# A change to a kernel

A Trainium2 kernel in raw Bass. Each change is traced through the code before it is run; then its result is given, and at the end why.

## The inputs

From the reference program:

~~~python
kernel_name = 'mk_conv_preact_d2_conv_nhwc192_42a537'
~~~

The reference program's inputs, by name, type and shape:

~~~text
x: float32 [4, 32, 32, 192]
L0_conv_W_in: float32 [192, 768]
L0_conv_conv_w: float32 [384, 1, 3, 3]
L0_conv_conv_b: float32 [384]
L0_conv_W_x: float32 [384, 44]
L0_conv_W_dt: float32 [12, 384]
L0_conv_b_dt: float32 [384]
L0_conv_A_log: float32 [384, 16]
L0_conv_D_param: float32 [384]
L0_conv_W_out: float32 [384, 192]
L0_conv_gamma: float32 [384]
L0_conv_beta: float32 [384]
L1_conv_W_in: float32 [192, 384]
L1_conv_b_in: float32 [384]
L1_conv_conv_w: float32 [384, 1, 3, 3]
L1_conv_ln_g: float32 [384]
L1_conv_ln_b: float32 [384]
L1_conv_W_out: float32 [384, 192]
L1_conv_b_out: float32 [192]
~~~

## The kernel

This version passes the check below. Parts that the changes do not touch are left out, as marked.

~~~python
from contextlib import ExitStack
import concourse.bass as bass
from concourse import mybir
F32 = mybir.dt.float32
I32 = mybir.dt.int32
ALU = mybir.AluOpType
ACT = mybir.ActivationFunctionType
AX = mybir.AxisListType
NB, HH, WW, DM = 4, 32, 32, 192
DI, NS, RK = 384, 16, 12
PX = HH * WW
NPOS = NB * PX
P = 128
CT = DI // P
MP, MT = 96, DM // 96
NX = 512
HP, WP = HH + 2, WW + 2
XD = RK + 2 * NS
GN_EPS, LN_EPS = 1e-5, 1e-5
DECAY, GAIN = 0.6, 0.4
TC = 32
NDIR = 4
SEG = NDIR * NB
SW = TC + 2
FORWARD, BY_ROW = (0, 1), (0, 2)
SETUP = 7
GUARD = 1e-12
HALF_LOG_GUARD = 13.815510557964274
CHUNK_GROUP = 4
SQRT, EXP_AND_LN, SILU = 3, 6, 18
DEAD = -104.0
class Names:
    pass
INNER = {"conv_w0": CT * 9, "conv_w1": CT * 9, "w_x": CT * XD, "a_log": CT * NS, "w_out0": CT * DM, "w_out1": CT * DM,
         "conv_b0": CT, "b_dt": CT, "d_skip": CT, "gamma0": CT, "beta0": CT, "b_in1": CT, "gamma1": CT, "beta1": CT,
         "ident": P}
MODEL = {"w_in0": MT * 2 * DI, "w_in1": MT * DI, "b_out1": MT, "group_avg": MP}
def unpack(packed, columns):
    parts, at = {}, 0
    for name, n in columns.items():
        tiles = 1 if name in ("ident", "group_avg") else CT if columns is INNER else MT
        part = packed[:, at:at + n]
        parts[name] = part if tiles == 1 or n == tiles else part.rearrange("p (t n) -> p t n", t=tiles)
        at += n
    return parts
def settle(eng, semaphore, count):
    eng.wait_ge(semaphore, 1)
    eng.wait_ge(semaphore, count)
def after(eng, semaphore, count):
    if not isinstance(count, int) or count > 0:
        eng.wait_ge(semaphore, count)
def wait_carriers(nc, t, spare):
    places = iter(range(spare.shape[-1]))
    def free_place():
        place = next(places)
        return spare[:, place:place + 1]
    one = t.gn_eps[0:1, 0:1]
    return (lambda: nc.vector.memset(free_place(), 0.0),
            lambda: nc.scalar.activation(free_place(), one, ACT.Copy),
# ... lines 60 to 66 stand in the diff
    with ExitStack() as ctx:
        sem = lambda what: ctx.enter_context(nc.semaphore(f"c_{what}"))
        sb = lambda what, shape: ctx.enter_context(nc.sbuf_tensor(f"c_{what}", shape, F32))
        psum = lambda what, shape: ctx.enter_context(nc.psum_tensor(f"c_{what}", shape, F32))
        pad = [sb(f"pad{c}", [P, HP, WP]) for c in range(CT)]
        diag = sb("diag", [P, len(TAPS), P])
        stats, channel, group_mean = sb("stats", [MP, MT, 2, 6]), sb("channel", [MP, MT, 2]), sb("group_mean", [MP, MT])
        spread, std, rstd, offset = (sb(what, [MP, MT]) for what in ("spread", "std", "rstd", "offset"))
        spare = sb("spare", [1, 32])
        ring, conv_ps, group_ps = psum("ring", [P, RING, NX]), psum("conv", [P, 2, ROWS, WW]), psum("group", [MP, MT])
        borders, diags, stats_done, channel_done = sem("borders"), sem("diags"), sem("stats_done"), sem("channel_done")
        group_mean_ready, group_steps, group_var_ready, std_ready, offset_steps, normed = (
            sem("group_mean_ready"), sem("group_steps"), sem("group_var_ready"), sem("std_ready"), sem("offset_steps"), sem("normed"))
        ring_ready, ring_read, conv_ready, finished = sem("ring_ready"), sem("ring_read"), sem("conv_ready"), sem("finished")
        taps_done = [sem(f"taps_done{c}") for c in VEC]
        block = ctx.enter_context(nc.Block())
        carry_waits_dve, carry_waits_act, carry_waits_pool = wait_carriers(nc, t, spare)
        inner_loaded, model_loaded, w_dt_loaded = sems.params
        cols = lambda half: slice(half * NX, (half + 1) * NX)
        item = lambda b, c, half: ITEMS * b + 2 * ORDER.index(c) + half
        @block.sync
        def _(sp):
            for b in range(NB):
                sp.dma_start(x[:, :, b, :], d["x"].rearrange("(k p) (b n) -> p k b n", p=MP, b=NB)[:, :, b, :]
                             ).then_inc(sems.x_in[b], 16)
        @block.gpsimd
        def _(pool):
# ... lines 94 to 100 stand in the diff
                pool.tensor_scalar(diag[:, k, :], t.ident[:, :], t.conv_w0[:, TEN, k:k + 1], None, ALU.mult).then_inc(diags, 1)
            pool.tensor_scalar(t.conv_w1, t.conv_w1, GAIN / 4 * (1 - DECAY ** 2), 1.0, ALU.mult, ALU.mult).then_inc(sems.fills, 1)
            pool.wait_ge(sems.fills, 4)
        @block.tensor
        def _(pe):
            def group_means(b):
                pe.wait_ge(channel_done, MT * (b + 1))
                after(pe, std_ready, b)
                pe.matmul(group_ps[:, :], t.group_avg, channel[:, :, 0], start=True, stop=True).then_inc(group_mean_ready, 1)
            def group_variances(b):
                pe.wait_ge(group_steps, 4 * b + 4)
                pe.matmul(group_ps[:, :], t.group_avg, spread[:, :], start=True, stop=True).then_inc(group_var_ready, 1)
            def project(b):
                pe.wait_ge(normed, MT * (b + 1))
                for c in ORDER:
                    for half in range(2):
                        place = item(0, c, half) % RING
                        after(pe, ring_read, item(b, c, half) - RING + 1)
                        for k in range(MT):
                            last = pe.matmul(ring[:, place, :], t.w_in0[:, k, c * P:(c + 1) * P], x[:, k, b, cols(half)],
                                             start=(k == 0), stop=(k == MT - 1))
                        last.then_inc(ring_ready, 1)
            def convolve(b, half):
# ... lines 124 to 129 stand in the diff
                                     start=(k == 0), stop=(k == len(TAPS) - 1))
                last.then_inc(conv_ready, 1)
            def turn(b, ahead):
                project(b)
                if ahead is not None:
                    group_means(ahead)
                convolve(b, 0)
                if ahead is not None:
                    group_variances(ahead)
                convolve(b, 1)
# ... lines 140 to 146 stand in the diff
            turn(NB - 1, None)
        @block.vector
        def _(dve):
            def channel_statistics(b):
                if isinstance(b, int) and b:
                    dve.wait_ge(group_steps, 4 * b)
                for k in range(MT):
                    for half in range(2):
                        dve.bn_stats(stats[:, k, half, :], x[:, k, b, cols(half)]).then_inc(stats_done, 1)
                dve.wait_ge(stats_done, 2 * MT * (b + 1))
                carry_waits_dve()
                for k in range(MT):
                    dve.bn_aggr(channel[:, k, :], stats[:, k, :, :]).then_inc(channel_done, 1)
            def group_spread(b):
                dve.wait_ge(group_mean_ready, b + 1)
                dve.tensor_copy(group_mean[:, :], group_ps[:, :]).then_inc(group_steps, 1)
                dve.wait_ge(group_steps, 4 * b + 1)
                dve.tensor_tensor(spread[:, :], channel[:, :, 0], group_mean[:, :], ALU.subtract).then_inc(group_steps, 1)
                dve.wait_ge(group_steps, 4 * b + 2)
                dve.tensor_tensor(spread[:, :], spread[:, :], spread[:, :], ALU.mult).then_inc(group_steps, 1)
                dve.wait_ge(group_steps, 4 * b + 3)
                dve.tensor_tensor(spread[:, :], spread[:, :], channel[:, :, 1], ALU.add).then_inc(group_steps, 1)
            def group_rstds(b):
                dve.wait_ge(std_ready, b + 1)
                after(dve, normed, MT * b)
                carry_waits_dve()
                dve.reciprocal(rstd[:, :], std[:, :]).then_inc(offset_steps, 1)
                dve.wait_ge(offset_steps, 2 * b + 1)
                dve.scalar_tensor_tensor(offset[:, :], group_mean[:, :], -1.0, rstd[:, :], ALU.mult, ALU.mult).then_inc(offset_steps, 1)
                for kept, value in ((t.gn_mean, group_mean), (t.gn_rstd, rstd)):
                    dve.tensor_copy(kept[:, :, bass.ds(b, 1)], value[:, :, None])
            def convolve(b, c, taps):
                if taps.start == 0:
                    dve.wait_ge(ring_read, item(b, c, 1) + 1)
                for k in taps:
                    (i, j) = TAPS[k]
                    window, out = pad[c][:, i:i + HH, j:j + WW], dst[:, b, c, :, :]
                    if k:
                        dve.wait_ge(taps_done[c], b * len(TAPS) + k)
                        dve.scalar_tensor_tensor(out, window, t.conv_w0[:, c, k:k + 1], out, ALU.mult, ALU.add
                                                 ).then_inc(taps_done[c], 1)
                    else:
                        dve.tensor_scalar(out, window, t.conv_w0[:, c, k:k + 1], t.conv_b0[:, c:c + 1], ALU.mult, ALU.add
                                          ).then_inc(taps_done[c], 1)
            def turn(b, ahead):
                convolve(b, 0, range(0, 1))
                if ahead is not None:
                    channel_statistics(ahead)
                convolve(b, 0, range(1, 5))
                if ahead is not None:
                    group_spread(ahead)
                convolve(b, 0, range(5, 9))
                convolve(b, 1, range(0, 2))
                if ahead is not None:
                    group_rstds(ahead)
                convolve(b, 1, range(2, 9))
            dve.wait_ge(sems.x_in[0], 16)
            channel_statistics(0)
            group_spread(0)
            group_rstds(0)
            dve.wait_ge(inner_loaded, 16)
            dve.wait_ge(sems.x_in[1], 16)
            turn(0, 1)
            for b in range(2, NB):
                dve.wait_ge(sems.x_in[b], 16)
            with dve.Fori(1, NB - 1) as b:
                turn(b, b + 1)
            turn(NB - 1, None)
        @block.scalar
        def _(act):
            def load_tables(which):
                act.add_instruction(mybir.InstLoadActFuncSet(name=nc.get_next_instruction_name(), act_func_set_id=which))
            def group_stds(b):
                load_tables(SQRT)
                act.wait_ge(group_var_ready, b + 1)
                act.activation(std[:, :], group_ps[:, :], ACT.Sqrt, bias=t.gn_eps[0:MP, :]).then_inc(std_ready, 1)
                load_tables(SILU)
            def normalise(b):
                act.wait_ge(offset_steps, 2 * b + 2)
                carry_waits_act()
                for k in range(MT):
                    act.activation(x[:, k, b, :], x[:, k, b, :], ACT.Identity, bias=offset[:, k:k + 1], scale=rstd[:, k:k + 1]
                                   ).then_inc(normed, 1)
            def pad_image(b, c):
                for half in range(2):
                    place = item(0, c, half) % RING
                    act.wait_ge(ring_ready, item(b, c, half) + 1)
                    if half == 0:
                        if c == TEN:
                            after(act, conv_ready, 2 * b)
                        else:
                            after(act, taps_done[c], b * len(TAPS))
                    act.activation(pad[c][:, 1 + half * ROWS:1 + (half + 1) * ROWS, 1:1 + WW],
                                   ring[:, place, :].rearrange("p (h w) -> p h w", w=WW), ACT.Copy).then_inc(ring_read, 1)
            def finish(b, c):
                out = dst[:, b, c, :, :]
                if c == TEN:
                    act.wait_ge(conv_ready, 2 * b + 2)
                    carry_waits_act()
                    act.activation(out, conv_ps[:, :, :, :].rearrange("p a h w -> p (a h) w"), ACT.Silu, bias=t.conv_b0[:, c:c + 1]
                                   ).then_inc(finished, 1)
                else:
                    act.wait_ge(taps_done[c], (b + 1) * len(TAPS))
                    carry_waits_act()
                    act.activation(out, out, ACT.Silu)
            def turn(b, ahead):
                if ahead is not None:
                    group_stds(ahead)
                finish(b, 0)
                if ahead is not None:
# ... lines 257 to 264 stand in the diff
            for place, name, loaded in ((t.model_params, "model_params", model_loaded), (t.inner_params, "inner_params", inner_loaded),
                                        (t.w_dt, "w_dt", w_dt_loaded)):
                act.dma_start(place[:, :], d[name]).then_inc(loaded, 16)
# ... lines 268 to 275 stand in the diff
                turn(b, b + 1)
            turn(NB - 1, None)
            act.wait_ge(w_dt_loaded, 16)
def selective_scans(nc, t, u, y):
    with ExitStack() as ctx:
        sem = lambda what: ctx.enter_context(nc.semaphore(f"ssm_{what}"))
        sb = lambda what, shape, dt=F32: ctx.enter_context(nc.sbuf_tensor(f"ssm_{what}", shape, dt))
        a_neg = sb("a_neg", [P, CT, NS])
        a_half = sb("a_half", [P, CT, NS])
        a_slow = sb("a_slow", [P, 2, CT])
        d_skip4 = sb("d_skip4", [P, CT])
        half_ident = sb("half_ident", [P, P])
        seg_mask = sb("seg_mask", [P, SEG, SW])
        carry = sb("carry", [P, NS, CT, SEG])
        xd = sb("xd", [XD, SEG * TC])
        dt = sb("dt", [P, CT, SEG, SW])
        cum = sb("cum", [P, CT, SEG, SW])
        dtu = sb("dtu", [P, CT, SEG, TC])
        gate = sb("gate", [P, CT, SEG, TC])
        decay = sb("decay", [P, CT, SEG, SW])
        drive = sb("drive", [P, CT, SEG, SW])
        h = sb("h", [P, CT, SEG, SW])
        hc = sb("hc", [P, CT, SEG, TC])
        min_cum = sb("min_cum", [P, CT])
        slowest = sb("slowest", [P, 2, CT])
        score = sb("score", [P, 2])
        top = sb("top", [1, 2])
        spare = sb("spare", [1, 2])
        flags = sb("flags", [1, 2], I32)
        ps_y = ctx.enter_context(nc.psum_tensor("ssm_ps_y", [P, CT, SEG, TC], F32))
        ps_bc = ctx.enter_context(nc.psum_tensor("ssm_ps_bc", [P, 2, 2, SEG, TC], F32))
        ps_x = ctx.enter_context(nc.psum_tensor("ssm_ps_x", [P, SEG * TC], F32))
        y_init, setup, a_exp, a_steps = sem("y_init"), sem("setup"), sem("a_exp"), sem("a_steps")
        xdbl_ready, xd_copied, pre_ready = sem("xdbl_ready"), sem("xd_copied"), sem("pre_ready")
        abs_done, exp_done, ln_done = sem("abs_done"), sem("exp_done"), sem("ln_done")
        dt_steps, dt_ready, cum_ready, dtu_ready = sem("dt_steps"), sem("dt_ready"), sem("cum_ready"), sem("dtu_ready")
        score_steps, score_ready, score_rows = sem("score_steps"), sem("score_ready"), sem("score_rows")
        top_ready, flags_ready, added = sem("top_ready"), sem("flags_ready"), sem("added")
        pair = lambda what: [[sem(f"{what}{g}{c}") for c in range(CT)] for g in range(2)]
        bc_ready = [sem("bc_ready0"), sem("bc_ready1")]
        tanh_done, gate_ready, gated = pair("tanh_done"), pair("gate_ready"), pair("gated")
        driven, scanned, hc_ready, summed = pair("driven"), pair("scanned"), pair("hc_ready"), pair("summed")
        saved = pair("saved")
        block = ctx.enter_context(nc.Block())
        def along(v, c, direction, k=slice(None)):
            v = v[:, :, :, :, :].rearrange("p b k h w -> p k b h w")
            i = c if direction in FORWARD else HH - 1 - c
            return v[:, k, :, i, :] if direction in BY_ROW else v[:, k, :, :, i]
        def at_ends(v, k, forward, backward):
            whole = v[:, :, :, :]
            (parts, tile, seg) = whole.ap[0], whole.ap[1], whole.ap[2]
            tiles = [[tile[0], len(k)]] if len(k) > 1 else []
            return bass.AP(tensor=whole.tensor, offset=whole.offset + k[0] * tile[0] + forward,
                           ap=[parts, *tiles, [seg[0] * SEG // 2 + backward - forward, 2], [seg[0], SEG // 2]])
        START, END = (0, SW - 1), (TC, 1)
        halves = lambda v: v.rearrange("p (f s) -> p f s", f=2)
        segs = lambda direction: slice(direction * NB, (direction + 1) * NB)
        before = lambda c, n: c * (NS - 1) + n - 1
        def chunks(eng, work, rest, close):
            live = [eng.alloc_register(f"live_any_{eng.engine}"), eng.alloc_register(f"live_rest_{eng.engine}")]
            for reg in live:
                eng.reg_mov(reg, 1)
            with eng.Fori(0, HH // CHUNK_GROUP) as group:
                with eng.If_ne(live[0], 0):
                    with eng.Fori(0, CHUNK_GROUP) as i:
                        c = group * CHUNK_GROUP + i
                        with eng.If_ne(live[0], 0):
                            work(c)
                            with eng.If_ne(live[1], 0):
                                rest(c)
                            close(c)
                            settle(eng, flags_ready, c + 1)
                            for j, reg in enumerate(live):
                                eng.reg_load(reg, flags[0:1, j:j + 1])
                        eng.nop()
                eng.nop()
        def states(eng, unit):
            with eng.Fori(1, NS - 1, 2) as n:
                unit(n, 1)
                unit(n + 1, 0)
            unit(NS - 1, 1)
        @block.gpsimd
        def _(pool):
# ... lines 359 to 362 left out
            def unit(c, n, g, count):
                for k in range(CT):
                    if g:
                        pool.wait_ge(scanned[1][k], 2 * count + 1)
                    pool.tensor_tensor(at_ends(drive, [k], *START), halves(carry[:, n, k, :]), halves(seg_mask[:, :, 1]), ALU.mult
# ... lines 368 to 370 left out
            def work(c):
                pool.wait_ge(dt_ready, c + 1)
                for r in range(NDIR):
                    pool.tensor_tensor(dtu[:, :, segs(r), :], dt[:, :, segs(r), 1:1 + TC], along(u, c, r), ALU.mult
# ... lines 375 to 382 left out
            chunks(pool, work, rest, lambda c: None)
        @block.scalar
        def _(act):
            act.activation(a_neg[:, :, :], t.a_log, ACT.Exp).then_inc(a_exp, 1)
            def unit(n, g, count):
                for k in range(CT):
                    if g:
                        act.wait_ge(scanned[1][k], 2 * count + 1)
                    act.activation(gate[:, k, :, :], cum[:, k, :, 1:1 + TC], ACT.Tanh, bias=t.half_log_guard[:, :],
                                   scale=a_half[:, k, bass.ds(n, 1)]).then_inc(tanh_done[g][k], 1)
                    act.activation(decay[:, k, :, 1:1 + TC], dt[:, k, :, 1:1 + TC], ACT.Exp, scale=a_neg[:, k, bass.ds(n, 1)])
                    act.wait_ge(tanh_done[g][k], count + 1)
                    act.activation(gate[:, k, :, :], gate[:, k, :, :], ACT.Identity, bias=1.0).then_inc(gate_ready[g][k], 1)
            def work(c):
                act.wait_ge(xdbl_ready, c + 1)
                act.activation(xd[:, :], ps_x[0:XD, :], ACT.Copy).then_inc(xd_copied, 1)
                for k in range(CT):
                    act.wait_ge(pre_ready, CT * c + k + 1)
                    act.activation(gate[:, k, :, :], ps_y[:, k, :, :], ACT.Abs, bias=t.b_dt[:, k:k + 1]).then_inc(abs_done, 1)
                act.wait_ge(abs_done, CT * c + CT)
                act.activation(gate[:, :, :, :], gate[:, :, :, :], ACT.Exp, scale=-1.0).then_inc(exp_done, 1)
                act.wait_ge(exp_done, c + 1)
                act.activation(dtu[:, :, :, :], gate[:, :, :, :], ACT.Ln, bias=1.0).then_inc(ln_done, 1)
                act.wait_ge(a_steps, 3)
                act.wait_ge(cum_ready, 2 * CT * c + 2 * CT)
                unit(0, 0, c)
            def rest(c):
                for k in range(CT):
                    act.wait_ge(scanned[0][k], 2 * c + 2)
                states(act, lambda n, parity: unit(n, 1, before(c, n)))
            chunks(act, work, rest, lambda c: None)
        @block.tensor
        def _(pe):
            for s in (*scanned[1], *summed[1], added):
                pe.sem_inc(s, 1)
            def spread(n, parity, g):
                for j in range(2):
                    row = RK + j * NS + n
                    last = pe.matmul(ps_bc[:, parity, j, :, :], t.ident[0:XD, row:row + 1].broadcast_to([XD, P]), xd[:, :],
                                     start=True, stop=True)
                last.then_inc(bc_ready[g], 1)
            def add_up(g, count):
                for k in range(CT):
                    pe.wait_ge(hc_ready[g][k], count + 1)
                    pe.matmul(ps_y[:, k, :, :], half_ident[:, :], hc[:, k, :, :], start=(g == 0), stop=(g == 0),
                              skip_group_check=True).then_inc(summed[g][k], 1)
            def work(c):
                pe.wait_ge(added, NDIR * c + 1)
                for r in range(NDIR):
                    for k in range(CT):
                        last = pe.matmul(ps_x[0:XD, r * NB * TC:(r + 1) * NB * TC], t.w_x[:, k, :], along(u, c, r, k),
                                         start=(k == 0), stop=(k == CT - 1))
                last.then_inc(xdbl_ready, 1)
                pe.wait_ge(xd_copied, c + 1)
                for k in range(CT):
                    pe.matmul(ps_y[:, k, :, :], t.w_dt[:, k * P:(k + 1) * P], xd[0:RK, :], start=True, stop=True
                              ).then_inc(pre_ready, 1)
                spread(0, 0, 0)
                pe.wait_ge(setup, SETUP)
                pe.wait_ge(score_ready, c + 1)
                for j in range(2):
                    last = pe.matmul(ps_x[0:1, j * P:(j + 1) * P], score[:, j:j + 1], t.ident, start=True, stop=True)
                last.then_inc(score_rows, 1)
                add_up(0, c)
            def rest(c):
                spread(1, 1, 1)
                for n in range(1, NS):
                    if n + 1 < NS:
                        spread(n + 1, (n + 1) % 2, 1)
                    add_up(1, before(c, n))
            chunks(pe, work, rest, lambda c: None)
        @block.vector
        def _(dve):
            dve.tensor_scalar(d_skip4[:, :], t.d_skip, float(NDIR), None, ALU.mult).then_inc(a_steps, 1)
            dve.wait_ge(a_exp, 1)
            dve.tensor_scalar(a_half[:, :, :], a_neg[:, :, :], -0.5, None, ALU.mult).then_inc(a_steps, 1)
            dve.wait_ge(a_steps, 2)
            dve.tensor_scalar(a_neg[:, :, :], a_neg[:, :, :], -1.0, None, ALU.mult).then_inc(a_steps, 1)
            dve.wait_ge(a_steps, 3)
            dve.tensor_reduce(a_slow[:, 0, :], a_neg[:, :, :], AX.X, ALU.max).then_inc(a_steps, 1)
# ... lines 463 to 470 stand in the diff
                dve.memset(seg_mask[:, :, end], 0.0).then_inc(a_steps, 1)
            dve.wait_ge(a_steps, 7)
            def scan(out, factor, term, done):
                for part in (slice(0, SEG // 2), slice(SEG // 2, SEG)):
                    lines = [v[:, part, :].rearrange("p s w -> p (s w)") for v in (out, factor, term)]
                    if part.start:
# ... lines 477 to 496 stand in the diff
                    dve.tensor_scalar(dt[:, k, :, 1:1 + TC], ps_y[:, k, :, :], t.b_dt[:, k:k + 1], 0.0, ALU.add, ALU.max
                                      ).then_inc(dt_steps, 1)
                dve.tensor_copy(at_ends(dt, range(CT), *START), at_ends(cum, range(CT), *END)).then_inc(dt_steps, 1)
                dve.wait_ge(exp_done, c + 1)
                dve.tensor_scalar(drive[:, :, :, 1:1 + TC], gate[:, :, :, :], 1.0, -1.0, ALU.add, ALU.add).then_inc(dt_steps, 1)
                dve.wait_ge(dt_steps, 7 * c + 5)
                dve.tensor_tensor(drive[:, :, :, 1:1 + TC], gate[:, :, :, :], drive[:, :, :, 1:1 + TC], ALU.subtract).then_inc(dt_steps, 1)
                dve.wait_ge(ln_done, c + 1)
                dve.wait_ge(dt_steps, 7 * c + 6)
                dve.tensor_tensor(drive[:, :, :, 1:1 + TC], drive[:, :, :, 1:1 + TC], dtu[:, :, :, :], ALU.add).then_inc(dt_steps, 1)
                dve.wait_ge(dt_steps, 7 * c + 7)
                dve.tensor_tensor(dt[:, :, :, 1:1 + TC], dt[:, :, :, 1:1 + TC], drive[:, :, :, 1:1 + TC], ALU.add).then_inc(dt_ready, 1)
                dve.wait_ge(dt_ready, c + 1)
                for k in range(CT):
                    scan(cum[:, k, :, :], seg_mask[:, :, :], dt[:, k, :, :], cum_ready)
                dve.wait_ge(cum_ready, 2 * CT * c + 2 * CT)
                dve.tensor_reduce(min_cum[:, :], at_ends(cum, range(CT), *END), AX.XY, ALU.min).then_inc(score_steps, 1)
                dve.wait_ge(score_steps, 3 * c + 1)
                for j in range(2):
                    dve.tensor_tensor(slowest[:, j, :], a_slow[:, j, :], min_cum[:, :], ALU.mult).then_inc(score_steps, 1)
                dve.wait_ge(score_steps, 3 * c + 3)
                dve.tensor_reduce(score[:, :], slowest[:, :, :], AX.X, ALU.max).then_inc(score_ready, 1)
                unit(0, 0, 0, c)
                dve.wait_ge(score_rows, c + 1)
                dve.tensor_reduce(top[:, :], ps_x[0:1, 0:2 * P].rearrange("p (j n) -> p j n", j=2), AX.X, ALU.max
                                  ).then_inc(top_ready, 1)
                dve.wait_ge(top_ready, c + 1)
                dve.tensor_scalar(flags[:, :], top[:, :], DEAD, None, ALU.is_gt).then_inc(flags_ready, 1)
            def rest(c):
                for k in range(CT):
                    settle(dve, summed[0][k], c + 1)
                states(dve, lambda n, parity: unit(n, parity, 1, before(c, n)))
                for k in range(CT):
                    dve.wait_ge(summed[1][k], before(c, NS) + 1)
                    dve.wait_ge(saved[1][k], before(c, NS))
                dve.memset(spare[:, 0:1], 0.0)
            def close(c):
                dve.wait_ge(y_init, CT)
                for k in range(CT):
                    settle(dve, summed[0][k], c + 1)
                    settle(dve, saved[0][k], c + 1)
                for place, r in enumerate(sorted(range(NDIR), key=lambda r: r not in BY_ROW)):
                    if place == NDIR // 2:
                        dve.wait_ge(added, NDIR * c + place + 1)
                        dve.memset(spare[:, 0:1], 0.0)
                    dve.tensor_tensor(along(y, c, r), ps_y[:, :, segs(r), :], along(y, c, r), ALU.add).then_inc(added, 1)
            chunks(dve, work, rest, close)
def gate_mix_and_project(nc, t, sems, d, out, y, u):
    VEC, TEN = (0, 1), 2
    TAPS = [(i, j) for i in range(3) for j in range(3)]
    ROWS = HH // 2
    ITEMS = 2 * CT
    MIX_X = (1 + GAIN / 2) / (GAIN / 4 * (1 - DECAY ** 2))
    with ExitStack() as ctx:
        sem = lambda what: ctx.enter_context(nc.semaphore(f"t_{what}"))
        sb = lambda what, shape: ctx.enter_context(nc.sbuf_tensor(f"t_{what}", shape, F32))
        psum = lambda what, shape: ctx.enter_context(nc.psum_tensor(f"t_{what}", shape, F32))
        whole_u = u[:, :, :, :, :].rearrange("p b k h w -> p (b k h w)")
        x = whole_u[0:MP, 0:MT * NPOS].rearrange("p (k b n) -> p k b n", k=MT, b=NB)
        turned = whole_u[:, MT * NPOS:MT * NPOS + CT * PX].rearrange("p (k w h) -> p k w h", k=CT, w=WW)
        factor = whole_u[:, MT * NPOS + CT * PX:].rearrange("p (l i) -> p l i", i=WW)
        xz, xn = sb("xz", [MP, MT, PX]), sb("xn", [MP, MT, PX])
        pad = [sb(f"pad{c}", [P, HP, WP]) for c in range(CT)]
        diag = sb("diag", [P, len(TAPS), P])
        square, gate = sb("square", [P, CT, NX]), sb("gate", [P, 2, CT, NX])
        sum_y, sum_square, rstd = sb("sum_y", [P, 2, NX]), sb("sum_square", [P, NX]), sb("rstd", [P, NX])
        ema = [sb("ema_w", [P, CT, HH, WW]), sb("ema_h", [P, CT, WW, HH])]
        stats, channel = sb("stats", [MP, MT, 2, 6]), sb("channel", [MP, MT, 2])
        group_mean, spread, group_rstd = sb("group_mean", [MP, MT]), sb("spread", [MP, MT]), sb("group_rstd", [MP, MT])
        shift, spare = sb("shift", [MP, MT]), sb("spare", [1, 64])
        mean_ps, var_ps = psum("mean_ps", [P, NX]), psum("var_ps", [P, NX])
        out_ps = psum("out_ps", [MP, MT, NX])
        ring = psum("ring", [P, 2, NX])
        conv_ps = psum("conv_ps", [P, 2, ROWS, WW])
        group_ps = conv_ps[0:MP, 0, 0, 0:MT]
        borders, diags, factors, shift_product, shift_ready = (
            sem("borders"), sem("diags"), sem("factors"), sem("shift_product"), sem("shift_ready"))
        sum_y_done, mean_ready, centred, squared = sem("sum_y_done"), sem("mean_ready"), sem("centred"), sem("squared")
        sum_square_done, var_ready, log_done, rstd_ready = (
            sem("sum_square_done"), sem("var_ready"), sem("log_done"), sem("rstd_ready"))
# ... lines 577 to 582 left out
        taps_done = [sem(f"taps_done{c}") for c in VEC]
# ... lines 584 to 593 left out
        inner = lambda image, excepted: not isinstance(image, int) or image not in excepted
# ... lines 595 to 621 left out
        def _(pool):
# ... lines 623 to 636 left out
            def turn(b, j):
# ... lines 638 to 642 left out
                if b is not None:
                    mix_columns(pool, b, TEN)
# ... lines 645 to 651 left out
            for c in range(CT):
                pool.memset(pad[c][:, :, :], 0.0).then_inc(borders, 1)
            for k in range(len(TAPS)):
                pool.tensor_scalar(diag[:, k, :], t.ident, t.conv_w1[:, TEN, k:k + 1], 1.0, ALU.mult, ALU.mult).then_inc(diags, 1)
# ... lines 656 to 661 left out
        def _(act):
# ... lines 663 to 685 left out
            def pad_image(i):
                for c in range(CT):
                    for half in range(2):
                        j = pad_item(0, c, half)
                        act.wait_ge(ring_ready, pad_item(i, c, half) + 1)
                        if c == TEN:
                            after(act, conv_ready, 2 * i)
                        else:
                            after(act, taps_done[c], len(TAPS) * i)
                        act.activation(pad[c][:, 1 + half * ROWS:1 + (half + 1) * ROWS, 1:1 + WW],
                                       ring[:, j % 2, :].rearrange("p (h w) -> p h w", w=WW), ACT.Identity,
                                       bias=t.b_in1[:, c:c + 1]).then_inc(ring_read, 1)
            def finish_conv(i, half):
                act.wait_ge(conv_ready, 2 * i + half + 1)
                after(act, ema_steps[1], (2 * CT + 1) * i - CT - 1)
                act.activation(y[:, i, TEN, rows(half), :], conv_ps[:, half, :, :], ACT.Copy).then_inc(conv_read, 1)
                act.activation(turned[:, TEN, :, rows(half)].rearrange("p w h -> p h w"), conv_ps[:, half, :, :], ACT.Copy
                               ).then_inc(conv_read, 1)
            def exchange(i, c):
                act.wait_ge(taps_done[c], len(TAPS) * (i + 1))
# ... lines 706 to 717 left out
            def turn(i, b, j):
                if j is not None:
                    gate_part(j)
                pad_image(i)
# ... lines 722 to 736 left out
            act.wait_ge(borders, CT)
# ... lines 738 to 746 left out
        def _(pe):
# ... lines 748 to 793 left out
            def convolve(i, half, taps):
                if taps.start == 0:
                    pe.wait_ge(ring_read, pad_item(i, TEN, 1) + 1)
                    pe.wait_ge(group_log, i + 1)
                    after(pe, conv_read, 4 * i)
                for k in taps:
                    di, dj = TAPS[k]
                    last = pe.matmul(conv_ps[:, half, :, :], diag[:, k, :],
                                     pad[TEN][:, half * ROWS + di:(half + 1) * ROWS + di, dj:dj + WW],
                                     start=(k == 0), stop=(k == len(TAPS) - 1))
                if taps.stop == len(TAPS):
# ... lines 805 to 814 left out
            def turn(i, b, j):
                if j is not None:
                    norm_and_z(j)
                for c in VEC:
# ... lines 819 to 821 left out
                project_local(i, TEN)
# ... lines 823 to 854 left out
            pe.wait_ge(diags, len(TAPS))
# ... lines 856 to 867 left out
        def _(dve):
# ... lines 869 to 932 left out
            def convolve(i, c, taps):
                if 0 in taps:
                    dve.wait_ge(ring_read, pad_item(i, c, 1) + 1)
                for k in taps:
                    di, dj = TAPS[k]
                    window, here = pad[c][:, di:di + HH, dj:dj + WW], y[:, i, c, :, :]
                    if k:
                        dve.wait_ge(taps_done[c], len(TAPS) * i + k)
# ... lines 941 to 945 left out
            def ema_forward(b, axis):
                if axis == 0:
                    dve.wait_ge(conv_read, 4 * (b + 1))
                    for c in VEC:
                        dve.wait_ge(taps_done[c], len(TAPS) * (b + 1))
                else:
                    dve.wait_ge(turned_ready, len(VEC) * (b + 1))
# ... lines 953 to 972 left out
            def turn(i, b, j):
# ... lines 974 to 990 left out
                ahead = 0 if b is not None else 3
                convolve(i, 0, range(0, ahead))
                gate_step(residual_gate, 0)
                for c in VEC:
                    final_step(lambda b: mix_columns(dve, b, c))
                convolve(i, 0, range(ahead, 5))
# ... lines 997 to 1037 left out
            for c in VEC:
# ... lines 1039 to 1042 left out
def build(nc, d, out):
    with ExitStack() as ctx:
        sb = lambda name, shape, dt=F32: ctx.enter_context(nc.sbuf_tensor(name, shape, dt))
        sem = lambda name: ctx.enter_context(nc.semaphore(name))
# ... lines 1047 to 1099 left out
~~~

## The check

Each version is built for the chip and then run in the instruction-level simulator with its race detector on. The run must end, and the outputs must be finite and agree with the reference within bounds. A version can fail by a data race, a semaphore race, a deadlock, NaN or inf, wrong values, a read of memory that it has not written, or a refusal by the build. The simulator fills memory that was never written with NaN and refuses most reads of bytes that still belong to an earlier tile.

## Change 1, to the kernel above

~~~diff
--- before.py
+++ after.py
@@ -60,7 +60,7 @@
             lambda: nc.gpsimd.tensor_tensor(free_place(), one, one, ALU.mult))
 def load_normalise_and_convolve(nc, t, sems, d, x, dst):
     VEC, TEN = (0, 1), 2
-    ORDER = (TEN, *VEC)
+    ORDER = (0, TEN, 1)
     TAPS = [(i, j) for i in range(3) for j in range(3)]
     ROWS = HH // 2
     ITEMS, RING = 2 * CT, 3
@@ -94,7 +94,7 @@
             pool.memset(t.gn_eps[:, :], GN_EPS).then_inc(sems.fills, 1)
             pool.memset(t.avg_inner[:, :], 1.0 / DI).then_inc(sems.fills, 1)
             pool.memset(t.half_log_guard[:, :], HALF_LOG_GUARD).then_inc(sems.fills, 1)
-            for c in range(CT):
+            for c in ORDER:
                 pool.memset(pad[c][:, :, :], 0.0).then_inc(borders, 1)
             pool.wait_ge(inner_loaded, 16)
             for k in range(len(TAPS)):
@@ -124,6 +124,8 @@
                 if half == 0:
                     pe.wait_ge(ring_read, item(b, TEN, 1) + 1)
                     after(pe, finished, b)
+                    if isinstance(b, int) and b == 0:
+                        pe.wait_ge(diags, len(TAPS))
                 for k, (i, j) in enumerate(TAPS):
                     last = pe.matmul(conv_ps[:, half, :, :], diag[:, k, :],
                                      pad[TEN][:, half * ROWS + i:(half + 1) * ROWS + i, j:j + WW],
@@ -140,7 +142,6 @@
             pe.wait_ge(model_loaded, 16)
             group_means(0)
             group_variances(0)
-            pe.wait_ge(diags, len(TAPS))
             turn(0, 1)
             with pe.Fori(1, NB - 1) as b:
                 turn(b, b + 1)
@@ -257,8 +258,8 @@
                     normalise(ahead)
                 finish(b, TEN)
                 if ahead is not None:
+                    pad_image(ahead, 0)
                     pad_image(ahead, TEN)
-                    pad_image(ahead, 0)
                 finish(b, 1)
                 if ahead is not None:
                     pad_image(ahead, 1)
@@ -268,8 +269,8 @@
             act.wait_ge(sems.fills, 1)
             group_stds(0)
             normalise(0)
-            act.wait_ge(borders, CT)
-            for c in ORDER:
+            for place, c in enumerate(ORDER):
+                act.wait_ge(borders, place + 1)
                 pad_image(0, c)
             turn(0, 1)
             with act.Fori(1, NB - 1) as b:
@@ -463,8 +464,9 @@
             dve.tensor_reduce(a_slow[:, 1, :], a_neg[:, :, 1:], AX.X, ALU.max).then_inc(a_steps, 1)
             dve.memset(seg_mask[:, :, :], 1.0).then_inc(setup, 1)
             dve.memset(carry[:, :, :, :], 0.0).then_inc(setup, 1)
-            for v in (decay, drive, dt, cum):
-                dve.memset(v[:, :, :, :], 0.0).then_inc(setup, 1)
+            for v in (decay, drive, dt):
+                dve.memset(v[:, :, :, 0:SW:SW - 1], 0.0).then_inc(setup, 1)
+            dve.memset(cum[:, :, :, 1:TC + 1:TC - 1], 0.0).then_inc(setup, 1)
             dve.tensor_scalar(half_ident[:, :], t.ident, 0.5, None, ALU.mult).then_inc(setup, 1)
             dve.wait_ge(setup, SETUP)
             for end in START:
@@ -477,20 +479,31 @@
                         lines = [v[:, ::-1] for v in lines]
                     dve.tensor_tensor_scan(*lines, 0.0, ALU.mult, ALU.add).then_inc(done, 1)
             def unit(n, parity, g, count):
-                for k in range(CT):
+                def drive_tile(k):
                     if k == 0:
                         dve.wait_ge(bc_ready[g], count + 1)
                     dve.wait_ge(gated[g][k], 2 * count + 2)
                     dve.tensor_tensor(drive[:, k, :, 1:1 + TC], gate[:, k, :, :], ps_bc[:, parity, 0, :, :], ALU.mult
                                       ).then_inc(driven[g][k], 1)
+                def scan_tile(k):
                     dve.wait_ge(driven[g][k], count + 1)
                     scan(h[:, k, :, :], decay[:, k, :, :], drive[:, k, :, :], scanned[g][k])
+                def weigh_tile(k):
                     dve.wait_ge(scanned[g][k], 2 * count + 2 + g)
                     if g:
                         dve.wait_ge(summed[1][k], count + 1)
                     dve.tensor_tensor(hc[:, k, :, :], h[:, k, :, 1:1 + TC], ps_bc[:, parity, 1, :, :], ALU.mult
                                       ).then_inc(hc_ready[g][k], 1)
                     dve.tensor_copy(halves(carry[:, n, k, :]), at_ends(h, [k], *END)).then_inc(saved[g][k], 1)
+                drive_tile(0)
+                drive_tile(1)
+                scan_tile(0)
+                drive_tile(2)
+                scan_tile(1)
+                weigh_tile(0)
+                scan_tile(2)
+                weigh_tile(1)
+                weigh_tile(2)
             def work(c):
                 for k in range(CT):
                     dve.wait_ge(abs_done, CT * c + k + 1)
~~~

### Trace

1. The hunks in order.
 - `ORDER` becomes (0, 2, 1). This moves `item`, the `ring` places and the `ring_ready`/`ring_read` counts.
 - The pool memsets of `pad[c]` follow `ORDER` (`borders`).
 - PE waits for `diags` inside `convolve` for b == 0, half 0, and the wait before `turn(0, 1)` goes.
 - ACT `turn` pads tile 0 before `TEN`.
 - ACT's first pads wait for `borders` 1, 2, 3 instead of 3 at once.
 - The scan setup clears only edge columns of `decay`, `drive`, `dt`, and two columns of `cum`.
 - DVE `unit` is split into drive, scan and weigh parts, issued 0,1 / s0 / 2 / s1 / w0 / s2 / w1 / w2.

2. Item numbers. `item` is 6b + 2·index + half: tile 0 has 6b, 6b+1; tile 2 has 6b+2, 6b+3; tile 1 has 6b+4, 6b+5. Three places divide 6, so places are 0,1 / 2,0 / 1,2 in every image. PE `project` walks `for c in ORDER`. ACT pads `for place, c in enumerate(ORDER)` for image 0, and 0, TEN, 1 in `turn`. Producer and consumer therefore agree. Did any pad keep the old order? No: `finish(b, 1)` followed by `pad_image(ahead, 1)` stays last.
 PE may write item 6b+3 (place 0) after `ring_read` ≥ 6b+1, which is the read of item 6b. The bank is free.

3. Is there a cycle in the new order? For b = 0:
 - ACT pads items 0 to 5 as PE projects. PE's last item, 5, needs `ring_read` 3, and ACT's prologue supplies it.
 - DVE `convolve(0, 0, range(0, 1))` needs 2, then computes statistics of image 1. PE `group_means(1)` needs those; `convolve(0, 0)` needs `ring_read` 4; `group_variances(1)` needs DVE `group_spread(1)`, which follows taps 1–4.
 - ACT `group_stds(1)` then runs, `finish(0, 0)` needs nine taps, `normalise(1)` needs DVE `group_rstds(1)`. DVE reaches it after `convolve(0, 1, range(0, 2))`, which needs `ring_read` 6, already given by ACT's prologue.
 - ACT `finish(0, TEN)` needs `conv_ready` 2, and PE finishes that before `project(1)`. `pad_image(1, 0)` needs `taps_done[0]` 9, already met; `pad_image(1, TEN)` needs `conv_ready` 2, already met; `finish(0, 1)` needs the remaining taps of DVE, which wait for nothing later.
 Middle trip b = 1 adds 6 to the ring counts, and PE `after(pe, finished, b)` is met by the prior `finish`. The last turn has no `ahead`. No cycle.

4. `borders`. Pool clears pad 0, then 2, then 1. ACT waits 1 before pad 0, 2 before pad 2, 3 before pad 1. Could count 1 come from another memset? The Trainium skill says a Pool instruction completes when all eight cores have finished, and each core takes its queue in order, so completion of the second implies the first. The only increments are these three.
 Readers: DVE `convolve(0, 0)` waits `ring_read` 2, after ACT's wait for 1; PE waits 4, after the wait for 2; DVE tile 1 waits 6, after the wait for 3. Borders are covered through ACT in every case.

5. `diags`. Who reads `diag`? Only the matmuls of `convolve`. The first is in `turn(0, 1)` with b the Python integer 0, half 0, so the wait is emitted. Half 1 and later images follow it on PE. `project(0)` uses `t.w_in0`, under `model_loaded`, and `x`, under `normed`.
 Did another reader lean on the removed wait? ACT's `bias=t.conv_b0` in `finish(0, TEN)` is behind `conv_ready` 2, hence behind `diags` 9, hence behind the pool's `inner_loaded`. The chain survives. Pool's path to 9 waits only on a DMA, so PE cannot hang there.

6. Does the earlier start of DVE tile 0 (count 2 rather than 4) expose a buffer? It reads `pad[0]`, complete at 2, and writes `dst[:, b, 0]`. Previously the same write could also overlap PE's reads of `x` for a later tile, so no new kind of overlap arises. Overwriting `pad[0]` for image b+1 still needs `taps_done[0]` ≥ 9(b+1).

7. Setup memsets. SW = 34, so `0:SW:SW - 1` gives columns 0 and 33; `1:TC + 1:TC - 1` is 1:33:31, columns 1 and 32. The increments are 1 + 1 + 3 + 1 + 1 = 7 = `SETUP`. Operands are fp32 in SBUF with in-range strides, legal for DVE.

8. Which bytes does a scan read that nobody wrote? A scan flattens all 34 columns.
 - `dt`: 1–32 written in `work` before `dt_ready`; forward column 0 and backward column 33 by the copy at `*START`; the opposite edge by the memset.
 - The copy's source is `at_ends(cum, ..., *END)`: forward 32, backward 1. At c = 0 those are exactly the two cleared columns. Columns 0, 2–31 and 33 of `cum` are written by the first scan before `cum_ready` lets Tanh read 1–32.
 - `decay`: ACT writes 1–32, edges stay zero.
 - `drive`: `drive_tile` writes 1–32, pool writes the start column, and the other edge stays zero.
 - `h` is written whole by the scan before any read.
 Later chunks never write the idle edges, so zeros persist. No NaN enters.

9. Are the memsets ordered with other engines' writes? Edge and interior are disjoint. Pool's start column is reached in its `unit` after `dt_ready`, which DVE signals after `dve.wait_ge(setup, SETUP)`; the lines joining pool's `work` to `unit` are left out, but `work` opens with `pool.wait_ge(dt_ready, c + 1)`. ACT's decay comes after `cum_ready`. Closed.

10. The new `unit`, read-after-write on DVE. The Trainium skill warns that its DRAIN does not make same-engine reads safe. drive→scan has `driven[g][k]` ≥ count+1, per k. scan→weigh and the carry copy have `scanned[g][k]` ≥ 2·count+2+g; with the PE preset of 1 for g = 1 and two increments per scan, count = 0 needs 3 = 1+2, count = 14 needs 31 = 1+30. Each wait precedes its first reader, so these hold in any interleaving. `bc_ready` is taken in `drive_tile(0)`, the first.

11. Can `drive_tile(2)` before `weigh_tile(0)` deadlock? It needs `gated[g][2]`. ACT for (n, k=2) needs `scanned[1][2]` ≥ 2·count+1, satisfied by the previous unit, plus its own `tanh_done`. Pool's printed wait is the same; its other lines are left out. Nothing printed on ACT or pool waits for `saved`, `hc_ready` or the current scan. `summed[1][k]` ≥ count+1 needs PE's previous `add_up`, whose `hc_ready` were all issued in the previous unit. PE takes k in 0, 1, 2, the order of the weighs. For g = 0, ACT's `rest` waits for scans that DVE has issued without needing `rest`.

12. Overwrites. ACT rewrites `gate[k]` and `decay[k]` only after scan k of the previous unit completed, which implies drive k completed. `drive_tile(k)` of the next unit overwrites `drive[k]` after `weigh_tile(k)` waited for scan k. `hc[k]` has `summed`.
 `h[k]`: the next `scan_tile(0)` follows the old `weigh_tile(2)` and two drives, likely more instructions than the copy of k = 0 needs, but what orders it is its wait on `driven[g][0]`, raised by a drive issued after that copy; for k = 2, weigh and copy are followed by drive, drive, scan(0), drive, scan(1), weigh(0) before scan(2), which waits on `driven[g][2]` in the same way. Before each overwrite `scan_tile(k)` waits for `driven[g][k]`, raised by a drive that DVE issued after the old unit's weighs and copies.

13. PSUM. `ps_bc` is four banks of 512 fp32. PE `spread(n + 1)` writes parity (n+1)%2 after `add_up(n − 1)` waited `hc_ready` for all three k, and all drives of unit n−1 precede those weighs on DVE. DVE in unit n reads the other parity. No bank is shared at once.

14. Weighing: the riskiest access is the copy of `cum` ends at c = 0 after the shrunken memset, closed by `cum[:, :, :, 1:TC + 1:TC - 1]`; the next is `diag` in PE, closed by the b == 0 wait. No fault was found; small doubt stays with the left-out pool lines. The forecast is a pass.

Verdict before the run: it passes the check (chance of passing: 90 in 100).

### Result

The version passed the check.

## Why change 1 passed

A near version read memory that it had not written, or went out of bounds:

~~~text
RuntimeError: Attempt to read data for sbuf tensor ssm_cum (id: 38) accessed memory that's potentially conflicting with
  - xn0 (line 1081, 
~~~

From that version to this one:

~~~diff
--- before.py
+++ after.py
@@ -465,6 +465,7 @@
             dve.memset(seg_mask[:, :, :], 1.0).then_inc(setup, 1)
             dve.memset(carry[:, :, :, :], 0.0).then_inc(setup, 1)
-            for v in (decay, drive, dt, cum):
+            for v in (decay, drive, dt):
                 dve.memset(v[:, :, :, 0:SW:SW - 1], 0.0).then_inc(setup, 1)
+            dve.memset(cum[:, :, :, 1:TC + 1:TC - 1], 0.0).then_inc(setup, 1)
             dve.tensor_scalar(half_ident[:, :], t.ident, 0.5, None, ALU.mult).then_inc(setup, 1)
             dve.wait_ge(setup, SETUP)
~~~

The place most easily broken is the first chunk's copy `dve.tensor_copy(at_ends(dt, range(CT), *START), at_ends(cum, range(CT), *END))`. With `START, END = (0, SW - 1), (TC, 1)` and SW = 34, it reads `cum` columns 32 (forward) and 1 (backward) before any scan has written `cum`. The old whole-tensor memset covered them.

The line that keeps it right is `dve.memset(cum[:, :, :, 1:TC + 1:TC - 1], 0.0)`, that is `1:33:31`, columns 1 and 32. The copy follows `dve.wait_ge(setup, SETUP)`. The zeros also give the scan its starting value.

The near version put `cum` in the loop over `0:SW:SW - 1`, so only columns 0 and 33 were cleared. Its message reports a read of `ssm_cum` that potentially conflicts with `xn0`: those bytes had not been written as `cum`. The message, cut off as printed, names no instruction; this copy is the likely reader, since the differing lines change only which `cum` columns are cleared. The deciding rule, no read of bytes that still belong to an earlier tile, comes from the check and the message.

`decay`, `drive` and `dt` need only the edges cleared: the copy's reads are of `cum`, and columns 1 to 32 of the other three are written before their scans. The setup count remains 1 + 1 + 3 + 1 + 1 = 7.

The trace in hindsight. The forecast was right. Step 8 decided it: it identified the copy's source as forward 32 and backward 1 and matched them to the cleared columns; step 14 named that access as the riskiest, and the near run supports it. Steps 9 and 11 leaned on left-out pool lines. In step 12, "more instructions than the copy of k = 0 needs" is a guess about timing; the ordering the code prints is the wait on `driven[g][k]` in `scan_tile`. The pass settles for the simulator the doubts on the `borders` counts, the `diags` wait and the reordered `unit`; it proves nothing about the chip.

To carry over. When a whole-tensor clear is cut down to selected columns, list for each tensor the columns read before its first full write; here `cum` is first read at its END columns 32 and 1, while the other three need the edges 0 and 33.
